# A change to a kernel

A Trainium2 kernel in raw Bass. Each change is traced through the code before it is run; then its result is given, and at the end why.

## The inputs

From the reference program:

~~~python
kernel_name = 'mk_xattn_ffn_d1_seqx_r8_46d9ff'
~~~

The reference program's inputs, by name, type and shape:

~~~text
x: float32 [64, 64, 128]
ctx_2048: float32 [64, 64, 256]
mask_BxS2_fk1: float32 [64, 64]
L0_xattn_W_src: float32 [256, 256]
L0_xattn_b_src: float32 [256]
L0_xattn_W_tgt: float32 [128, 128]
L0_xattn_b_tgt: float32 [128]
L0_xattn_W_out: float32 [128, 256]
L0_xattn_b_out: float32 [128]
L0_ffn_w_gate: float32 [352, 128]
L0_ffn_w_up: float32 [352, 128]
L0_ffn_w_down: float32 [128, 352]
~~~

## The kernel

This version passes the check below. Parts that the changes do not touch are left out, as marked.

~~~python
from contextlib import ExitStack
import concourse.bass as bass
from concourse import mybir
F32 = mybir.dt.float32
BF16 = mybir.dt.bfloat16
ALU = mybir.AluOpType
ACT = mybir.ActivationFunctionType
AX = mybir.AxisListType
P = 128
B, S, D = 64, 64, 128
C = 256
I = 352
H, HD = 8, 16
BLK = 16
TILES = 4
GT = TILES * P
NG = B * S // GT
NT = NG * TILES
PAIRS = H // 2
SUB = PAIRS - 1
IP = 384
NB_X, NB_H = D // BLK, I // BLK
# ... lines 23 to 26 left out
UNITS = NT // 2
LAST_U = UNITS - 1
# ... lines 29 to 32 left out
FLOOR = 1.0 + 2.0 ** -20
MAGIC = 2.0 ** 22
# ... lines 35 to 38 left out
def on(g):
    return 0 <= g < NG
# ... lines 41 to 48 left out
def xattn_ffn(nc, x, ctxT, mask_pairs, mask_rows, WsT, bkvq, WtT, WoT, bo, wg, wu, wd, out):
    with ExitStack() as ctx:
        def sb(name, shape, dt=F32):
            return ctx.enter_context(nc.sbuf_tensor(name, shape, dt))
        def sem(name):
            return ctx.enter_context(nc.semaphore(name))
# ... lines 55 to 58 left out
        head_of = sb("head_of", [P, 2])
        bk_of = sb("bk_of", [P, 2])
# ... lines 61 to 82 left out
        k_bd = [sb(f"k_bd{s}", [P, 2, GT]) for s in range(2)]
# ... lines 84 to 96 left out
        hh = [sb(f"hh{i}", [P, 2 * NB_H, BLK + 1]) for i in range(2)]
        amh = [sb(f"amh{i}", [P, 2 * NB_H]) for i in range(2)]
        ivr = [sb(f"ivr{i}", [P, 2 * NB_H]) for i in range(2)]
        ivh = [sb(f"ivh{i}", [P, 2 * NB_H]) for i in range(2)]
        sch = [sb(f"sch{i}", [P, 2 * NB_H]) for i in range(4)]
        wq_y, wq_a, wq_u = (sb(n, [P, WALL, BLK]) for n in ("wq_y", "wq_a", "wq_u"))
        yh, rh = ([w[:, i * 2 * NB_H:(i + 1) * 2 * NB_H, :] for i in range(2)] for w in (wq_y, wq_u))
# ... lines 104 to 106 left out
        uh = mask_bc[:, 2 * GT + 2 * I:2 * GT + 4 * I].rearrange("p (t i) -> p t i", t=2)
# ... lines 108 to 111 left out
        a_pair = ctx.enter_context(nc.psum_tensor("a_pair", [P, 2, 512], F32))
        bank = {i: ctx.enter_context(nc.psum_tensor(f"bank{i}", [P, 512], F32)) for i in (0, 1, 4, 5, 6, 7)}
        banks = [a_pair[:, i - 2, :] if i in (2, 3) else bank[i] for i in range(8)]
        s_bank, av_bank, o_bank, w0, w1 = banks[0:4], banks[4], banks[5], banks[6], banks[7]
        gu_bank, ah, d_bank, t_bank = (w0, w1, av_bank), a_pair[:, :, 0:I], o_bank, banks[0:2]
        last_av = banks[1]
        at_bank, last_d, next_d = (w0, av_bank), (d_bank, d_bank, d_bank, banks[2]), w1
        ld_x = [sem(f"ld_x{g}") for g in range(NG)]
        ld_c = [sem(f"ld_c{g}") for g in range(NG)]
        ld_m = [sem(f"ld_m{g}") for g in range(NG)]
        ld_ws, ld_wt, ld_b, ld_o, ld_fw, ld_mb0, ld_mb = (
            sem(n) for n in ("ld_ws", "ld_wt", "ld_b", "ld_o", "ld_fw", "ld_mb0", "ld_mb"))
        out_d = [sem(f"out_d{s}") for s in range(2)]
        c_zero, c_id, c_sel, c_head, c_bk, mb_zero, v_zero, hq_zero, w_zero, nm_ok, bo_pe, bo_ok = (
            sem(n) for n in ("c_zero", "c_id", "c_sel", "c_head", "c_bk", "mb_zero", "v_zero", "hq_zero",
                             "w_zero", "nm_ok", "bo_pe", "bo_ok"))
        w_t, w_sb, wam_ok, wup_ok, wiv_ok, wy_ok, wa_ok, wu_ok, wr_ok, wq_ok = (
            sem(n) for n in ("w_t", "w_sb", "wam_ok", "wup_ok", "wiv_ok", "wy_ok", "wa_ok", "wu_ok", "wr_ok", "wq_ok"))
        stat1, aggr1, var1, nm1_ok, rstd1, nb1_ok, xn_ok, xb_ok = (
            sem(n) for n in ("stat1", "aggr1", "var1", "nm1_ok", "rstd1", "nb1_ok", "xn_ok", "xb_ok"))
        pe_xnT, pe_k, pe_q, pe_v, pe_s, pe_mm, pe_T, pe_av, pe_rd, pe_o = (
            sem(n) for n in ("pe_xnT", "pe_k", "pe_q", "pe_v", "pe_s", "pe_mm", "pe_T", "pe_av", "pe_rd", "pe_o"))
        xnT_ok, k_ok, qm_ok, v_ok, mx_ok, p_ok, sum_ok, rd_ok, rb_ok, pT_ok, av_ok, updT_ok, x2_ok = (
            sem(n) for n in ("xnT_ok", "k_ok", "qm_ok", "v_ok", "mx_ok", "p_ok", "sum_ok", "rd_ok", "rb_ok", "pT_ok",
                             "av_ok", "updT_ok", "x2_ok"))
        stat2, aggr2, var2, nm2_ok, rstd2, xn2_ok, am2_ok, sc2_ok, up2_ok, iv2_ok, y2_ok, a2_ok, u2_ok, r2_ok, xq_ok = (
            sem(n) for n in ("stat2", "aggr2", "var2", "nm2_ok", "rstd2", "xn2_ok", "am2_ok", "sc2_ok", "up2_ok",
                             "iv2_ok", "y2_ok", "a2_ok", "u2_ok", "r2_ok", "xq_ok"))
        pe_x0, x0_ok, pe_t, t_ok, pe_g, pe_u, pe_dn = (
            sem(n) for n in ("pe_x0", "x0_ok", "pe_t", "t_ok", "pe_g", "pe_u", "pe_dn"))
        sg_ok, h_ok, amh_ok, ivr_ok, ivh_ok, sch_ok, yh_ok, ah_ok, uh_ok, rh_ok, hq_ok, d_ok = (
            sem(n) for n in ("sg_ok", "h_ok", "amh_ok", "ivr_ok", "ivh_ok", "sch_ok", "yh_ok", "ah_ok",
                             "uh_ok", "rh_ok", "hq_ok", "d_ok"))
        yt_ok, at_ok, ut_ok, rt_ok = (sem(n) for n in ("yt_ok", "at_ok", "ut_ok", "rt_ok"))
        hqt_ok = [sem(f"hqt_ok{t}") for t in range(2)]
        yo_ok = [sem(f"yo_ok{g}") for g in range(NG)]
        x_tiles = x.rearrange("(n p) d -> p n d", p=P)
        out_tiles = out.rearrange("(n p) d -> p n d", p=P)
        cT_halves = ctxT.rearrange("(c p) t -> p c t", p=P)
        t_place = evacuations()
# ... lines 152 to 157 stand in the diff
        def past(eng, semaphore, value):
            if value > 0:
                eng.wait_ge(semaphore, value)
        def load_pairs(eng, p, t, loaded):
            eng.dma_start(mask_b[32 * p:32 * p + 2, t, :].rearrange("b n s -> b (n s)"),
                          mask_pairs[:, t.start * S:t.stop * S]).then_inc(loaded, 16)
        block = ctx.enter_context(nc.Block())
        @block.sync
        def _(sp):
            def load_x(g):
                sp.dma_start(x_all[:, tiles(g), :], x_tiles[:, tiles(g), :]).then_inc(ld_x[g], 16)
            def load_c(g):
                past(sp, pe_v, g - 3)
                sp.dma_start(cT[g % 4][:, :, :], cT_halves[:, :, g * GT:(g + 1) * GT]).then_inc(ld_c[g], 16)
            def load_m(g):
                t = slice(g * GT, (g + 1) * GT)
                sp.dma_start(mask_bc[:, t], mask_rows[:, t].to_broadcast([P, GT])).then_inc(ld_m[g], 16)
            def store(g):
                sp.wait_ge(yo_ok[g], 1)
                sp.dma_start(out_tiles[:, tiles(g), :], y_out[g % 2][:, :, :]).then_inc(out_d[g % 2], 16)
            def store_last(part, t):
                sp.wait_ge(yo_ok[NG - 1], part)
                n = slice(NT - TILES + t.start, NT - TILES + t.stop)
# ... lines 181 to 184 left out
            for p in range(PAIRS // 2):
                load_pairs(sp, p, slice(0, TILES), ld_mb0)
# ... lines 187 to 193 left out
            sp.dma_start(w_all[:, WBLK:WBLK + NB_H, :].rearrange("p n k -> p (n k)"), wd).then_inc(ld_fw, 16)
# ... lines 195 to 212 left out
            store_last(1, slice(0, TILES - 1))
            store_last(2, slice(TILES - 1, TILES))
# ... lines 215 to 217 left out
        def _(pool):
            def rstd1_only(g):
                pool.wait_ge(aggr1, g + 1)
                nc.gpsimd.tensor_scalar(ve1[:, tiles(g)], mv1[:, tiles(g), 1], EPS, 1.0, ALU.add, ALU.mult).then_inc(var1, 1)
                pool.wait_ge(var1, g + 1)
                nc.gpsimd.tensor_tensor(rs1[:, tiles(g)], ve1[:, tiles(g)], minus_half[:, :], ALU.pow).then_inc(rstd1, 1)
            def rstd1_of(g):
                pool.wait_ge(aggr1, g + 1)
                nc.gpsimd.tensor_scalar(ve1[:, tiles(g)], mv1[:, tiles(g), 1], EPS, 1.0, ALU.add, ALU.mult).then_inc(var1, 1)
                nc.gpsimd.tensor_scalar(nm1[:, tiles(g)], mv1[:, tiles(g), 0], -1.0, 0.0, ALU.mult, ALU.add).then_inc(nm1_ok, 1)
# ... lines 228 to 231 left out
                nc.gpsimd.tensor_tensor(nb1[:, tiles(g)], nm1[:, tiles(g)], rs1[:, tiles(g)], ALU.mult).then_inc(nb1_ok, 1)
            def rstd2_of(g):
                pool.wait_ge(aggr2, g + 1)
                nc.gpsimd.tensor_scalar(ve2[:, tiles(g)], mv2[:, tiles(g), 1], EPS, 1.0, ALU.add, ALU.mult).then_inc(var2, 1)
                nc.gpsimd.tensor_scalar(nm2[:, tiles(g)], mv2[:, tiles(g), 0], -1.0, 0.0, ALU.mult, ALU.add).then_inc(nm2_ok, 1)
                pool.wait_ge(var2, g + 1)
                nc.gpsimd.tensor_tensor(rs2[:, tiles(g)], ve2[:, tiles(g)], minus_half[:, :], ALU.pow).then_inc(rstd2, 1)
            def xn2_of(g):
# ... lines 240 to 244 left out
                for j in range(TILES):
                    n = g * TILES + j
                    last = nc.gpsimd.tensor_scalar(xn2[:, j * NB_X:(j + 1) * NB_X, :].rearrange("p n k -> p (n k)"),
                                                   x_all[:, n, :], nm2[:, n:n + 1], rs2[:, n:n + 1], ALU.add, ALU.mult)
                last.then_inc(xn2_ok, 1)
            def scales2_of(g):
                pool.wait_ge(am2_ok, g + 1)
                past(pool, iv2_ok, g)
                nc.gpsimd.tensor_scalar(up2[:, :], am2[:, :], SIXTH_UP, TINY_UP, ALU.mult, ALU.max).then_inc(up2_ok, 1)
                past(pool, xq_ok, g)
                nc.gpsimd.tensor_scalar(sc2[:, :], am2[:, :], -1.0 / 6.0, -TINY, ALU.mult, ALU.min).then_inc(sc2_ok, 1)
            def weights_product(c):
                b = w_thirds[c]
                pool.wait_ge(wr_ok, c + 1)
                nc.gpsimd.tensor_tensor(w_all[:, b, :], wq_u[:, b, :],
                                        wq_nsc[:, b].unsqueeze(2).to_broadcast([P, b.stop - b.start, BLK]),
                                        ALU.mult).then_inc(wq_ok, 1)
            def add_bias(g):
# ... lines 263 to 265 left out
                nc.gpsimd.tensor_tensor(xs, xs, b_out[:, :, :].to_broadcast([P, TILES, D]), ALU.add).then_inc(xb_ok, 1)
# ... lines 267 to 272 left out
            def y_of(g):
                pool.wait_ge(iv2_ok, g + 1)
                past(pool, r2_ok, g)
                nc.gpsimd.tensor_tensor(y2[:, :, :], xn2[:, :, :],
                                        iv2[:, :].unsqueeze(2).to_broadcast([P, TILES * NB_X, BLK]),
                                        ALU.mult).then_inc(y2_ok, 1)
            def xq_of(g):
                pool.wait_ge(r2_ok, g + 1)
                pool.wait_ge(sc2_ok, g + 1)
                nc.gpsimd.tensor_tensor(xq_all[:, tiles(g), :].rearrange("p t (n k) -> p (t n) k", k=BLK),
                                        r2[:, :, :],
                                        sc2[:, :].unsqueeze(2).to_broadcast([P, TILES * NB_X, BLK]),
                                        ALU.mult).then_inc(xq_ok, 1)
# ... lines 286 to 301 left out
            nc.gpsimd.tensor_scalar(neg_mask[:, tiles(0), :], mask_b[:, tiles(0), :], BIG, -BIG,
                                    ALU.mult, ALU.add).then_inc(nm_ok, 1)
# ... lines 304 to 306 left out
            nc.gpsimd.tensor_scalar(neg_mask[:, TILES:, :], mask_b[:, TILES:, :], BIG, -BIG,
                                    ALU.mult, ALU.add).then_inc(nm_ok, 1)
# ... lines 309 to 311 left out
            def attn_step(k):
                g1, g2, g4, g5 = k, k - 1, k - 3, k - 4
# ... lines 314 to 320 left out
                if k == 1:
                    rstd1_of(2)
                    pool.wait_ge(wiv_ok, 1)
                    nc.gpsimd.tensor_tensor(wq_y[:, :, :], w_all[:, :, :],
                                            wq_iv[:, :].unsqueeze(2).to_broadcast([P, WALL, BLK]),
                                            ALU.mult).then_inc(wy_ok, 1)
                if on(g1) and g1 > 1:
                    add_bias(g1)
                if on(g4):
                    y_of(g4)
                if on(g2):
                    expand_reciprocals(g2)
# ... lines 333 to 336 left out
                if on(g1 + 2) and k > 1:
                    rstd1_of(g1 + 2)
# ... lines 339 to 344 left out
            def y_unit(u):
# ... lines 346 to 348 left out
                past(pool, rh_ok, u - 1)
                nc.gpsimd.tensor_tensor(yh[i][:, :, :], hh[i][:, :, 0:BLK],
                                        ivh[i][:, :].unsqueeze(2).to_broadcast([P, 2 * NB_H, BLK]),
                                        ALU.mult).then_inc(yh_ok, 1)
            def h_scales(u):
                pool.wait_ge(amh_ok, u + 1)
                past(pool, hq_ok, u - 3)
                nc.gpsimd.tensor_scalar(sch[u % 4][:, :], amh[u % 2][:, :], -1.0 / 6.0, -TINY,
                                        ALU.mult, ALU.min).then_inc(sch_ok, 1)
            def hq_unit(u):
                i = u % 2
                pool.wait_ge(rh_ok, u + 1)
                pool.wait_ge(sch_ok, u + 1)
                past(pool, pe_t, t_place["h", 2 * u - 3] + 1 if u >= 2 else 0)
                nc.gpsimd.tensor_tensor(hq[i][:, :, 0:I].rearrange("p t (n k) -> p t n k", k=BLK),
                                        rh[i][:, :, :].rearrange("p (t n) k -> p t n k", t=2),
                                        sch[u % 4][:, :].rearrange("p (t n) -> p t n", t=2).unsqueeze(3).to_broadcast(
                                            [P, 2, NB_H, BLK]),
                                        ALU.mult).then_inc(hq_ok, 1)
            def y_tile(t):
                pool.wait_ge(ivh_ok, UNITS)
                pool.wait_ge(h_ok, NT)
                pool.wait_ge(rh_ok, LAST_U - 1)
                b = slice(t * NB_H, (t + 1) * NB_H)
                nc.gpsimd.tensor_tensor(yh[1][:, b, :], hh[1][:, b, 0:BLK],
                                        ivh[1][:, b].unsqueeze(2).to_broadcast([P, NB_H, BLK]), ALU.mult).then_inc(yt_ok, 1)
# ... lines 375 to 381 stand in the diff
                                        sch[u % 4][:, b].unsqueeze(2).to_broadcast([P, NB_H, BLK]),
                                        ALU.mult).then_inc(hq_ok, 1)
            def hq_first_tile():
                pool.wait_ge(rt_ok, 1)
                pool.wait_ge(sch_ok, UNITS)
                pool.wait_ge(pe_t, t_place["h", NT - 5] + 1)
                nc.gpsimd.tensor_tensor(hq[1][:, 0, 0:I].rearrange("p (n k) -> p n k", k=BLK), rh[1][:, 0:NB_H, :],
                                        sch[LAST_U % 4][:, 0:NB_H].unsqueeze(2).to_broadcast([P, NB_H, BLK]),
                                        ALU.mult).then_inc(hqt_ok[0], 1)
            for u in range(UNITS + 2):
                if 0 <= u - 2 < LAST_U - 1:
                    hq_unit(u - 2)
                if u - 2 == LAST_U - 1:
                    hq_tile(0)
                    hq_tile(1)
                if u == 5:
                    xq_of(NG - 2)
                if u < UNITS:
                    h_scales(u)
                if u < LAST_U:
                    y_unit(u)
                if u == LAST_U:
# ... lines 404 to 424 left out
        def _(act):
# ... lines 426 to 442 left out
                        last = nc.scalar.copy(val[s][64 * e:64 * e + 64, :, b, :, HD * e:HD * (e + 1)],
                                              vp[64 * b:64 * b + 64, :, :, e, :])
                last.then_inc(v_ok, 1)
            def av_evac(g):
                act.wait_ge(pe_av, g + 1)
                past(act, updT_ok, g)
                nc.scalar.copy(updU[:, :], (av_bank if g < NG - 1 else last_av)[:, :]).then_inc(av_ok, 1)
            def xnT_evac(g):
                act.wait_ge(pe_xnT, g + 1)
                past(act, pe_o, g - 2)
                nc.scalar.copy(xnT[g % 3][:, :], w0[:, :]).then_inc(xnT_ok, 1)
            def k_evac(g, e):
                act.wait_ge(pe_k, g + 1)
                past(act, pe_s, g - 1)
                act.wait_ge(c_bk, 1)
                evac = nc.scalar.activation(k_bd[g % 2][:, e, :], w1[:, :], ACT.Identity,
                                            bias=bk_of[:, e:e + 1], scale=head_of[:, e:e + 1])
                evac.then_inc(k_ok, 1)
# ... lines 461 to 467 stand in the diff
                act.wait_ge(pe_mm, g * SUB + p + 1)
                past(act, pe_T, n + 1 - 2 * PAIRS)
                past(act, sum_ok, n + 1 - 2 * PAIRS)
                nc.scalar.activation(pr, s_bank[p][:, :], ACT.Exp, scale=float(HD) ** -0.5).then_inc(p_ok, 1)
            def probT_evac(g, p):
                act.wait_ge(pe_T, g * PAIRS + p + 1)
                past(act, pe_av, g)
                nc.scalar.copy(probT[p][:, :, :].rearrange("p j c -> p (j c)"), s_bank[p][:, :]).then_inc(pT_ok, 1)
            def y2_abs(g):
                act.wait_ge(y2_ok, g + 1)
                past(act, r2_ok, g)
                nc.scalar.activation(a2[:, :, :], y2[:, :, :], ACT.Abs, scale=MAGIC).then_inc(a2_ok, 1)
            def weight_evac(c):
                act.wait_ge(w_t, c + 1)
                if c < 2:
                    nc.scalar.copy(guT[:, c, :], av_bank[:, 0:I]).then_inc(w_sb, 1)
                else:
                    nc.scalar.copy(wdT[:, :, :].rearrange("p c n -> p (c n)"), av_bank[:, 0:IP]).then_inc(w_sb, 1)
            def x0_evac():
                act.wait_ge(pe_x0, 1)
                nc.scalar.copy(xqT[0][:, :], w1[:, :]).then_inc(x0_ok, 1)
# ... lines 489 to 496 left out
            for p in range(PAIRS // 2, PAIRS):
                load_pairs(act, p, slice(0, TILES), ld_mb0)
# ... lines 499 to 501 left out
            for p in range(PAIRS):
                load_pairs(act, p, slice(TILES, NT), ld_mb)
            def attn_step(k):
                g1, g2, g3, g4 = k, k - 1, k - 2, k - 3
                if on(g1) and k > 1:
                    normalise1(g1)
                if 0 <= k - 6 < 3:
                    weight_evac(k - 6)
                if on(g2):
                    v_evac(g2)
# ... lines 512 to 515 left out
                    av_evac(g3)
                if on(g1) and k > 0:
                    xnT_evac(g1)
                    if k == 2:
                        act.wait_ge(wy_ok, 1)
                        for b in w_thirds:
                            nc.scalar.activation(wq_a[:, b, :], wq_y[:, b, :], ACT.Abs, scale=MAGIC).then_inc(wa_ok, 1)
                    k_evac(g1, 0)
                if k == NG:
                    x0_evac()
                if on(g2):
                    exp(g2, 0)
                    exp(g2, 1)
                    exp(g2, 2)
                    if k < NG:
                        probT_evac(g2, 0)
                    exp(g2, 3)
                    if k == NG:
                        probT_evac(g2, 0)
# ... lines 535 to 541 stand in the diff
                if on(g4) and g4 < NG - 3:
                    y2_abs(g4)
            for k in range(NG + 1):
                attn_step(k)
            def h_abs(u):
                act.wait_ge(yh_ok, u + 1)
                past(act, rh_ok, u)
                nc.scalar.activation(ah, yh[u % 2][:, :, :].rearrange("p (t n) k -> p t (n k)", t=2), ACT.Abs,
                                     scale=MAGIC).then_inc(ah_ok, 1)
            def xqT_evac(g):
                place = t_place["x", g]
                act.wait_ge(pe_t, place + 1)
                past(act, pe_u, (g - 1) * TILES)
                nc.scalar.copy(xqT[g % 2][:, :], t_bank[place % 2][:, :]).then_inc(t_ok, 1)
            def hT_evac(n):
                place = t_place["h", n]
                act.wait_ge(pe_t, place + 1)
                past(act, pe_dn, n - 1)
                nc.scalar.copy(hT[n % 2][:, :, :].rearrange("p c t -> p (c t)"),
                               t_bank[place % 2][:, 0:IP]).then_inc(t_ok, 1)
            def h_inverse(u):
                act.wait_ge(ivr_ok, u + 1)
                past(act, yh_ok, u - 1)
                nc.scalar.activation(ivh[u % 2][:, :], ivr[u % 2][:, :], ACT.Copy, scale=SIX_DOWN).then_inc(ivh_ok, 1)
            def abs_tile(t):
                act.wait_ge(yt_ok, t + 1)
                act.wait_ge(h_ok, NT)
                nc.scalar.activation(at_bank[t][:, 0:I], yh[1][:, t * NB_H:(t + 1) * NB_H, :].rearrange("p n k -> p (n k)"),
                                     ACT.Abs, scale=MAGIC).then_inc(at_ok, 1)
            def down_evac(g):
                act.wait_ge(pe_dn, (g + 1) * TILES)
                past(act, out_d[g % 2], 16 * (g // 2))
                nc.scalar.copy(y_out[g % 2][:, :, :].rearrange("p t d -> p (t d)"),
                               (d_bank if g == D_BY_ACT[0] else next_d)[:, :]).then_inc(d_ok, 1)
            for m in range(NT + LAG + 1):
                if m >= NT and (m - LAG - 1) % TILES == 0 and (m - LAG - 1) // TILES - 1 in D_BY_ACT:
                    down_evac((m - LAG - 1) // TILES - 1)
                if m < NT:
                    silu(m)
                if m % 2 == 0 and 0 < m < NT:
                    h_inverse(m // 2 - 1)
                if m == 0:
                    y2_abs(NG - 3)
# ... lines 585 to 600 stand in the diff
        @block.vector
        def _(dve):
            nc.vector.memset(calm[:, :], 0.0).then_inc(calm_ok, 1)
            nc.vector.memset(mask_b[:, 0:TILES, :], 0.0).then_inc(mb_zero, 1)
            nc.vector.memset(mask_b[:, TILES:, :], 0.0).then_inc(mb_zero, 1)
            def stats(g, st, mv, st_ok, ag_ok):
                for j in range(TILES):
                    n = g * TILES + j
                    last = nc.vector.bn_stats(st[:, n, :], x_all[:, n, :])
                last.then_inc(st_ok, 1)
                dve.wait_ge(st_ok, g + 1)
                for j in range(TILES):
                    n = g * TILES + j
                    last = nc.vector.bn_aggr(mv[:, n, :], st[:, n, :])
                last.then_inc(ag_ok, 1)
            def stats1(g):
                dve.wait_ge(ld_x[g], 16)
                stats(g, st1, mv1, stat1, aggr1)
            def normalise1(g):
                dve.wait_ge(rstd1, g + 1)
                dve.wait_ge(aggr1, g + 1)
                for j in range(TILES):
                    n = g * TILES + j
                    last = nc.vector.tensor_scalar(xn[g][:, j, :], x_all[:, n, :], mv1[:, n, 0:1], rs1[:, n:n + 1],
                                                   ALU.subtract, ALU.mult)
# ... lines 626 to 629 left out
            def q_masked(g):
# ... lines 631 to 634 left out
                past(dve, pe_s, g - 1)
                nc.vector.scalar_tensor_tensor(out=q_m[g % 2][:, :], in0=w0[:, :], scalar=b_q,
                                               in1=mask_bc[:, g * GT:(g + 1) * GT],
                                               op0=ALU.add, op1=ALU.mult).then_inc(qm_ok, 1)
            def row_max(g, p):
                n = g * PAIRS + p
                dve.wait_ge(pe_s, g + 1)
                past(dve, *((sub_ok, g) if p == SUB else (pe_mm, (g - 1) * SUB + p + 1)))
# ... lines 643 to 645 left out
            def minus_max(g):
                n = g * PAIRS + SUB
                dve.wait_ge(mx_ok, n + 1)
                past(dve, pe_T, n + 1 - 2 * PAIRS)
                past(dve, sum_ok, n + 1 - 2 * PAIRS)
                nc.vector.tensor_tensor(prob[g % 2][SUB][:, :, :].rearrange("r j (e s) -> r (j e) s", s=S),
                                        s_bank[SUB][:, :].rearrange("r (h s) -> r h s", s=S),
                                        mx[SUB][:, :, :].rearrange("r j e -> r (j e)").unsqueeze(2).to_broadcast(
                                            [P, 2 * TILES, S]),
                                        ALU.subtract).then_inc(sub_ok, 1)
            def row_sum(g, p):
                dve.wait_ge(p_ok, g * PAIRS + p + 1)
                past(dve, rd_ok, g)
                nc.vector.tensor_reduce(den[:, :, p, :], prob[g % 2][p][:, :, :].rearrange("r j (e s) -> r j e s", e=2),
                                        AX.X, ALU.add).then_inc(sum_ok, 1)
# ... lines 661 to 664 left out
            def update(g):
# ... lines 666 to 668 left out
                nc.vector.tensor_tensor(updT[:, :], o_bank[:, :], updU[:, :], ALU.mult).then_inc(updT_ok, 1)
            def x2_add(g):
                dve.wait_ge(pe_o, g + 1)
                dve.wait_ge(xb_ok, g + 1)
                xs = x_all[:, tiles(g), :]
                nc.vector.tensor_tensor(xs, o_bank[:, :].rearrange("p (t d) -> p t d", t=TILES), xs, ALU.add).then_inc(x2_ok, 1)
            def block_max(g):
                dve.wait_ge(xn2_ok, g + 1)
                past(dve, up2_ok, g)
                past(dve, sc2_ok, g)
                nc.vector.tensor_reduce(am2[:, :], xn2[:, :, :], AX.X, ALU.max,
                                        apply_absolute_value=True).then_inc(am2_ok, 1)
            def block_reciprocal(g):
                dve.wait_ge(up2_ok, g + 1)
                past(dve, y2_ok, g)
                nc.vector.reciprocal(iv2[:, :], up2[:, :]).then_inc(iv2_ok, 1)
            def s3_round(g):
                dve.wait_ge(a2_ok, g + 1)
                dve.wait_ge(y2_ok, g + 1)
                nc.vector.scalar_tensor_tensor(out=u2[:, :, :], in0=a2[:, :, :], scalar=FLOOR * MAGIC, in1=y2[:, :, :],
                                               op0=ALU.max, op1=ALU.add).then_inc(u2_ok, 1)
                dve.wait_ge(u2_ok, g + 1)
# ... lines 691 to 696 stand in the diff
                nc.vector.tensor_reduce(wq_am[:, :], w_all[:, :, :], AX.X, ALU.max,
                                        apply_absolute_value=True).then_inc(wam_ok, 1)
            def weights_scales():
                dve.wait_ge(wam_ok, 1)
                nc.vector.tensor_scalar(wq_up[:, :], wq_am[:, :], SIXTH_UP, TINY_UP, ALU.mult, ALU.max).then_inc(wup_ok, 1)
                nc.vector.tensor_scalar(wq_nsc[:, :], wq_am[:, :], -1.0 / 6.0, -TINY, ALU.mult, ALU.min).then_inc(wam_ok, 1)
                dve.wait_ge(wup_ok, 1)
                nc.vector.reciprocal(wq_iv[:, :], wq_up[:, :]).then_inc(wiv_ok, 1)
            def weights_round_up(c):
                b = w_thirds[c]
                dve.wait_ge(wy_ok, 1)
                dve.wait_ge(wa_ok, c + 1)
                nc.vector.scalar_tensor_tensor(out=wq_u[:, b, :], in0=wq_a[:, b, :], scalar=FLOOR * MAGIC,
                                               in1=wq_y[:, b, :], op0=ALU.max, op1=ALU.add).then_inc(wu_ok, 1)
            def weights_round_down(c):
                b = w_thirds[c]
                dve.wait_ge(wu_ok, c + 1)
                nc.vector.scalar_tensor_tensor(out=wq_u[:, b, :], in0=wq_a[:, b, :], scalar=FLOOR * MAGIC,
                                               in1=wq_u[:, b, :], op0=ALU.max, op1=ALU.subtract).then_inc(wr_ok, 1)
# ... lines 716 to 719 left out
            nc.vector.tensor_reduce(head_of[:, :], ident[:, :].rearrange("r (q e d) -> r e q d", e=2, d=HD),
                                    AX.XY, ALU.add).then_inc(c_head, 1)
            dve.wait_ge(c_head, 1)
            dve.wait_ge(ld_b, 16)
            nc.vector.tensor_scalar(bk_of[:, :], head_of[:, :], b_k, None, ALU.mult).then_inc(c_bk, 1)
            normalise1(0)
            nc.vector.memset(w_all[64:P, 0:WBLK, :], 0.0).then_inc(w_zero, 1)
            nc.vector.memset(w_all[:, WBLK + NB_H:WALL, :], 0.0).then_inc(w_zero, 1)
            dve.wait_ge(pe_xnT, 1)
            nc.vector.tensor_copy(xnT[0][:, :], w0[:, :]).then_inc(xnT_ok, 1)
            def attn_step(k):
                g1, g2, g3, g4 = k, k - 1, k - 2, k - 3
                if on(g4):
                    x2_add(g4)
                    stats2(g4)
                if on(g2):
                    for p in range(PAIRS):
                        row_max(g2, p)
                if k == 1:
# ... lines 739 to 750 stand in the diff
                    q_masked(g1)
                if k < 2:
                    stats1(k + 1)
                if k == 1:
                    weights_scales()
                if on(g2):
                    for p in range(PAIRS):
                        row_sum(g2, p)
                        if p == 0 and on(g4):
                            block_reciprocal(g4)
                    reciprocals(g2)
                elif on(g4):
                    block_reciprocal(g4)
                if k == 1:
                    dve.wait_ge(bo_pe, 1)
                    dve.wait_ge(ld_o, 32)
                    nc.vector.tensor_tensor(b_out[:, 0, :], o_bank[:, 0:D], b_out[:, 0, :], ALU.add).then_inc(bo_ok, 1)
                    stats1(3)
                if on(g1 + 2) and k > 1:
                    stats1(g1 + 2)
# ... lines 771 to 786 left out
            def h_product(n):
# ... lines 788 to 790 left out
                past(dve, yh_ok, u - 1)
                nc.vector.tensor_tensor(hh[u % 2][:, t * NB_H:(t + 1) * NB_H, 0:BLK],
                                        gu_bank[(2 * n + 1) % 3][:, 0:I].rearrange("p (n k) -> p n k", k=BLK),
                                        sg[n % 2][:, :].rearrange("p (n k) -> p n k", k=BLK), ALU.mult).then_inc(h_ok, 1)
            def h_max(u):
                dve.wait_ge(h_ok, 2 * u + 2)
                dve.wait_ge(pad_ok, 2)
                past(dve, sch_ok, u - 1)
                nc.vector.tensor_reduce(amh[u % 2][:, :], hh[u % 2][:, :, :], AX.X, ALU.max,
                                        apply_absolute_value=True).then_inc(amh_ok, 1)
            def h_reciprocal(u):
                dve.wait_ge(amh_ok, u + 1)
                past(dve, ivh_ok, u - 1)
                nc.vector.reciprocal(ivr[u % 2][:, :], amh[u % 2][:, :]).then_inc(ivr_ok, 1)
            def h_round(u):
                i = u % 2
                dve.wait_ge(ah_ok, u + 1)
                dve.wait_ge(yh_ok, u + 1)
                past(dve, rh_ok, u)
                nc.vector.scalar_tensor_tensor(out=uh, in0=ah, scalar=FLOOR * MAGIC,
                                               in1=yh[i][:, :, :].rearrange("p (t n) k -> p t (n k)", t=2),
                                               op0=ALU.max, op1=ALU.add).then_inc(uh_ok, 1)
                dve.wait_ge(uh_ok, u + 1)
                past(dve, hq_ok, u - 1)
# ... lines 815 to 820 stand in the diff
                nc.vector.tensor_tensor(y_out[g % 2][:, :, :], d_bank[:, :].rearrange("p (t d) -> p t d", t=TILES),
                                        x_all[:, tiles(g), :], ALU.add).then_inc(yo_ok[g], 1)
            def residual_sum(g):
                dve.wait_ge(d_ok, D_BY_ACT.index(g) + 1)
                ys = y_out[g % 2][:, :, :]
                nc.vector.tensor_tensor(ys, ys, x_all[:, tiles(g), :], ALU.add).then_inc(yo_ok[g], 1)
            def residual_last(t):
                dve.wait_ge(pe_dn, NT - TILES + t.stop)
                xs = x_all[:, NT - TILES + t.start:NT - TILES + t.stop, :]
                nc.vector.tensor_tensor(xs, last_d[t.start][:, t.start * D:t.stop * D].rearrange("p (t d) -> p t d", d=D),
                                        xs, ALU.add).then_inc(yo_ok[NG - 1], 1)
            def round_tile(t):
                b = slice(t * NB_H, (t + 1) * NB_H)
                dve.wait_ge(at_ok, t + 1)
                dve.wait_ge(yt_ok, t + 1)
                dve.wait_ge(rh_ok, LAST_U)
                nc.vector.scalar_tensor_tensor(out=uh[:, t, :], in0=at_bank[t][:, 0:I], scalar=FLOOR * MAGIC,
                                               in1=yh[1][:, b, :].rearrange("p n k -> p (n k)"),
                                               op0=ALU.max, op1=ALU.add).then_inc(ut_ok, 1)
                dve.wait_ge(ut_ok, t + 1)
                dve.wait_ge(hq_ok, LAST_U - 1)
                nc.vector.scalar_tensor_tensor(out=rh[1][:, b, :].rearrange("p n k -> p (n k)"), in0=at_bank[t][:, 0:I],
                                               scalar=FLOOR * MAGIC, in1=uh[:, t, :],
                                               op0=ALU.max, op1=ALU.subtract).then_inc(rt_ok, 1)
            def hq_last_tile():
                dve.wait_ge(rt_ok, 2)
                dve.wait_ge(sch_ok, UNITS)
                dve.wait_ge(pe_t, t_place["h", NT - 5] + 1)
                nc.vector.tensor_tensor(hq[1][:, 1, 0:I].rearrange("p (n k) -> p n k", k=BLK), rh[1][:, NB_H:, :],
                                        sch[LAST_U % 4][:, NB_H:].unsqueeze(2).to_broadcast([P, NB_H, BLK]),
                                        ALU.mult).then_inc(hqt_ok[1], 1)
            for m in range(NT + LAG + 2):
                if m < NT:
                    h_product(m)
                if (m - LAG) % TILES == 0 and 0 <= (m - LAG) // TILES - 1 < D_BY_ACT[0]:
# ... lines 856 to 863 stand in the diff
                    hq_last_tile()
                if m % 2 and m < NT:
                    h_max(m // 2)
# ... lines 867 to 875 stand in the diff
                    s3_round(NG - 2)
                if m == 11:
                    stats2(NG - 1)
                if m == 15:
# ... lines 880 to 886 stand in the diff
            residual_last(slice(0, TILES - 1))
            residual_last(slice(TILES - 1, TILES))
        @block.tensor
        def _(pe):
            def bias_of_values():
                pe.wait_ge(ld_o, 32)
                pe.wait_ge(ld_b, 16)
                nc.tensor.matmul(o_bank[:, 0:D], b_v.to_broadcast([P, P]), woT[:, 1, :],
                                 start=True, stop=True).then_inc(bo_pe, 1)
            def scores(g):
                s = g % 2
                pe.wait_ge(nm_ok, 1 if g == 0 else 2)
                pe.wait_ge(c_sel, PAIRS - 1)
                past(pe, pT_ok, g * PAIRS)
                for p in range(PAIRS):
                    r = slice(32 * p, 32 * p + 2)
                    nc.tensor.matmul(s_bank[p][:, :], sel[r, :, :].rearrange("r b s -> r (b s)"),
                                     neg_mask[r, tiles(g), :].unsqueeze(2).to_broadcast([2, TILES, 2, S]),
                                     start=True, stop=False, skip_group_check=True)
                pe.wait_ge(qm_ok, g + 1)
                pe.wait_ge(k_ok, 2 * g + 2)
                for j in range(TILES):
                    for b in range(2):
                        t = slice(j * P + b * S, j * P + (b + 1) * S)
                        for p in range(PAIRS):
                            r = slice(32 * p, 32 * p + 32)
                            last = nc.tensor.matmul(s_bank[p][64 * b:64 * b + 64, j * P:(j + 1) * P],
                                                    q_m[s][r, t], k_bd[s][r, :, t],
                                                    start=False, stop=True, skip_group_check=True)
                last.then_inc(pe_s, 1)
            def minus_max(g, p):
                pe.wait_ge(mx_ok, g * PAIRS + p + 1)
                nc.tensor.matmul(s_bank[p][:, :], neg_ident[:, :],
                                 mx[p][:, :, :].rearrange("r j e -> r (j e)").unsqueeze(2).to_broadcast([P, 2 * TILES, S]),
                                 start=False, stop=True, skip_group_check=True).then_inc(pe_mm, 1)
# ... lines 922 to 952 left out
            def k_project(g):
                pe.wait_ge(ld_ws, 16)
                pe.wait_ge(ld_c[g], 16)
                past(pe, k_ok, 2 * g)
                for c in range(2):
                    last = nc.tensor.matmul(w1[:, :], wsT[:, c, 0:D], cT[g % 4][:, c, :], start=(c == 0), stop=(c == 1))
                last.then_inc(pe_k, 1)
# ... lines 960 to 971 left out
            def out_project(g):
                pe.wait_ge(updT_ok, g + 1)
                for j in range(TILES):
                    t = slice(j * P, (j + 1) * P)
# ... lines 976 to 992 left out
            def x0_transpose():
                pe.wait_ge(xq_ok, 1)
                pe.wait_ge(k_ok, 2 * NG)
                for j in range(TILES):
                    last = nc.tensor.transpose(w1[:, j * P:(j + 1) * P], xq_all[:, j, :], ident[:, :])
# ... lines 998 to 1006 left out
            def gate_up(n):
                g, j = n // TILES, n % TILES
                t = slice(j * P, (j + 1) * P)
# ... lines 1010 to 1023 left out
            def h_transpose(n):
                place, u = t_place["h", n], n // 2
                if u < LAST_U:
                    pe.wait_ge(hq_ok, u + 1 + (n == NT - 3))
# ... lines 1028 to 1035 left out
            def down(n):
                g, j = n // TILES, n % TILES
                pe.wait_ge(t_ok, t_place["h", n] + 1)
                bank = d_bank if g < NG - 2 else next_d if g == NG - 2 else last_d[j]
                if n == NT - 1:
                    pe.wait_ge(rh_ok, LAST_U)
                if j == 0:
                    if g == NG - 1:
                        pe.wait_ge(d_ok, 1)
                    elif g == NG - 2:
                        pe.wait_ge(h_ok, NT - 1)
                    elif g > 0:
                        pe.wait_ge(yo_ok[g - 1], 1)
                    pe.wait_ge(x2_ok, NG)
                    pe.wait_ge(w_sb, 3)
                for c in range(3):
                    last = nc.tensor.matmul(bank[:, j * P:(j + 1) * P], hT[n % 2][:, c, :], wdT[:, c, :],
                                            start=(c == 0), stop=(c == 2))
                last.then_inc(pe_dn, 1)
            def warm_up(count):
# ... lines 1056 to 1062 stand in the diff
                if on(g2):
                    scores(g2)
                if k == 1:
                    v_project(0, 0)
                    v_project(0, 1)
                    k_project(1)
                if on(g3):
                    attend(g3)
                    spread_reciprocals(g3)
                if k == 0:
                    k_project(0)
                    xn_transpose(0)
                    warm_up(8)
                    q_project(0)
                    warm_up(10)
                elif on(g1):
                    xn_transpose(g1)
                    if k > 1:
                        k_project(g1)
                if k == NG:
                    x0_transpose()
# ... lines 1084 to 1093 stand in the diff
                    v_project(g1, 0)
                if on(g2):
                    prob_transpose(g2, 2)
                if k == 1:
# ... lines 1098 to 1106 stand in the diff
                if 0 <= k - 5 < 3:
                    weight_transpose(k - 5)
            for k in range(NG + 1):
                attn_step(k)
            gate_up(0)
            attend(NG - 1)
            for m in range(NT + LAG + 1):
                if 1 <= m < NT:
                    gate_up(m)
                if m == 1:
                    spread_reciprocals(NG - 1)
                if m == 3:
                    out_project(NG - 1)
                if m % TILES == 1 and on(m // TILES + 1):
                    xq_transpose(m // TILES + 1)
                if 0 <= m - LAG < NT:
                    h_transpose(m - LAG)
                if 0 <= m - LAG - 1:
# ... lines 1125 to 1154 left out
~~~

## The check

Each version is built for the chip and then run in the instruction-level simulator with its race detector on. The run must end, and the outputs must be finite and agree with the reference within bounds. A version can fail by a data race, a semaphore race, a deadlock, NaN or inf, wrong values, a read of memory that it has not written, or a refusal by the build. The simulator fills memory that was never written with NaN and refuses most reads of bytes that still belong to an earlier tile.

## Change 1, to the kernel above

~~~diff
--- before.py
+++ after.py
@@ -152,6 +152,7 @@
         pad_ok = sem("pad_ok")
         sub_ok = sem("sub_ok")
         calm_ok = sem("calm_ok")
+        up_tile_ok, round_tile_ok = sem("up_tile_ok"), sem("round_tile_ok")
         w_thirds = (slice(0, WBLK // 2), slice(WBLK // 2, WBLK), slice(WBLK, WALL))
         def tiles(g):
             return slice(g * TILES, (g + 1) * TILES)
@@ -375,7 +376,10 @@
             def hq_tile(t):
                 u = LAST_U - 1
                 b = slice(t * NB_H, (t + 1) * NB_H)
-                pool.wait_ge(rh_ok, u + 1)
+                if t == 0:
+                    pool.wait_ge(round_tile_ok, 1)
+                else:
+                    pool.wait_ge(rh_ok, u + 1)
                 pool.wait_ge(sch_ok, u + 1)
                 pool.wait_ge(pe_t, t_place["h", 2 * u - 3] + 1)
                 nc.gpsimd.tensor_tensor(hq[u % 2][:, t, 0:I].rearrange("p (n k) -> p n k", k=BLK), rh[u % 2][:, b, :],
@@ -461,7 +465,7 @@
             def exp(g, p):
                 n = g * PAIRS + p
                 pr = prob[g % 2][p][:, :, :].rearrange("p j c -> p (j c)")
-                if p == SUB:
+                if p == SUB and g < NG - 1:
                     act.wait_ge(sub_ok, g + 1)
                     nc.scalar.activation(pr, pr, ACT.Exp, scale=float(HD) ** -0.5).then_inc(p_ok, 1)
                     return
@@ -535,7 +539,7 @@
                         nc.scalar.activation(warm[:, :], minus_half[:, :], ACT.Silu)
                     probT_evac(g2, 1)
                     probT_evac(g2, 2)
-                if on(g1) and k > 0:
+                if on(g1) and k > 1:
                     k_evac(g1, 1)
                 if on(g2):
                     probT_evac(g2, 3)
@@ -585,16 +589,16 @@
                     av_evac(NG - 1)
                 if m % TILES == 1 and on(m // TILES + 1):
                     xqT_evac(m // TILES + 1)
-                if m == 8:
-                    y2_abs(NG - 2)
-                if m == 19:
-                    y2_abs(NG - 1)
                 if 0 <= m - LAG < NT:
                     hT_evac(m - LAG)
                 if m == NT:
                     h_inverse(LAST_U)
                 if m % 2 and 0 <= (m - 3) // 2 < LAST_U:
                     h_abs((m - 3) // 2)
+                if m == 8:
+                    y2_abs(NG - 2)
+                if m == 19:
+                    y2_abs(NG - 1)
                 if m == 2 * LAST_U + 3:
                     abs_tile(0)
                     abs_tile(1)
@@ -691,6 +695,11 @@
                 past(dve, xq_ok, g)
                 nc.vector.scalar_tensor_tensor(out=r2[:, :, :], in0=a2[:, :, :], scalar=FLOOR * MAGIC, in1=u2[:, :, :],
                                                op0=ALU.max, op1=ALU.subtract).then_inc(r2_ok, 1)
+            def k_block(g, e):
+                dve.wait_ge(pe_k, g + 1)
+                past(dve, pe_s, g - 1)
+                nc.vector.tensor_scalar(k_bd[g % 2][:, e, :], w1[:, :], head_of[:, e:e + 1], bk_of[:, e:e + 1],
+                                        ALU.mult, ALU.add).then_inc(k_ok, 1)
             def weights_maxima():
                 dve.wait_ge(ld_fw, 16 * 3)
                 dve.wait_ge(w_zero, 2)
@@ -739,12 +748,13 @@
                     normalise1(1)
                 if on(g3):
                     update(g3)
-                if on(g2):
+                if on(g2) and k < NG:
                     minus_max(g2)
                 if on(g4):
                     block_max(g4)
                 if k == 1:
                     weights_maxima()
+                    k_block(1, 1)
                 if k == 2:
                     weights_round_up(0)
                 if on(g1):
@@ -815,6 +825,20 @@
                 nc.vector.scalar_tensor_tensor(out=rh[i][:, :, :].rearrange("p (t n) k -> p t (n k)", t=2), in0=ah,
                                                scalar=FLOOR * MAGIC, in1=uh,
                                                op0=ALU.max, op1=ALU.subtract).then_inc(rh_ok, 1)
+            def h_round_tile(t):
+                u = LAST_U - 1
+                b = slice(t * NB_H, (t + 1) * NB_H)
+                dve.wait_ge(ah_ok, u + 1)
+                dve.wait_ge(yh_ok, u + 1)
+                past(dve, rh_ok, u)
+                nc.vector.scalar_tensor_tensor(out=uh[:, t, :], in0=ah[:, t, :], scalar=FLOOR * MAGIC,
+                                               in1=yh[u % 2][:, b, :].rearrange("p n k -> p (n k)"),
+                                               op0=ALU.max, op1=ALU.add).then_inc(up_tile_ok, 1)
+                dve.wait_ge(up_tile_ok, t + 1)
+                past(dve, hq_ok, u - 1)
+                nc.vector.scalar_tensor_tensor(out=rh[u % 2][:, b, :].rearrange("p n k -> p (n k)"), in0=ah[:, t, :],
+                                               scalar=FLOOR * MAGIC, in1=uh[:, t, :],
+                                               op0=ALU.max, op1=ALU.subtract).then_inc(rh_ok if t else round_tile_ok, 1)
             def residual(g):
                 dve.wait_ge(pe_dn, (g + 1) * TILES)
                 past(dve, out_d[g % 2], 16 * (g // 2))
@@ -856,8 +880,11 @@
                     residual((m - LAG) // TILES - 1)
                 if m == 0:
                     s3_round(NG - 3)
-                if m % 2 == 0 and 0 <= m // 2 - 2 < LAST_U:
+                if m % 2 == 0 and 0 <= m // 2 - 2 < LAST_U - 1:
                     h_round(m // 2 - 2)
+                if m // 2 - 2 == LAST_U - 1 and m % 2 == 0:
+                    h_round_tile(0)
+                    h_round_tile(1)
                 if m == 2 * LAST_U + 4:
                     round_tile(0)
                     round_tile(1)
@@ -867,9 +894,10 @@
                     h_reciprocal(m // 2)
                 if m == 0:
                     update(NG - 1)
+                if m == 3:
+                    block_max(NG - 2)
                 if m == 4:
                     x2_add(NG - 1)
-                    block_max(NG - 2)
                 if m == 6:
                     block_reciprocal(NG - 2)
                 if m == 9:
@@ -880,7 +908,7 @@
                     block_max(NG - 1)
                 if m == 17:
                     block_reciprocal(NG - 1)
-                if m == 20:
+                if m == 21:
                     s3_round(NG - 1)
             for g in D_BY_ACT:
                 residual_sum(g)
@@ -1056,7 +1084,7 @@
                 for _ in range(count):
                     nc.tensor.matmul(av_bank[:, 0:P], calm[:, :], calm[:, :], start=True, stop=True)
             pe.wait_ge(calm_ok, 1)
-            warm_up(62)
+            warm_up(42)
             pe.wait_ge(c_id, 3)
             def attn_step(k):
                 g1, g2, g3 = k, k - 1, k - 2
@@ -1084,10 +1112,14 @@
                 if on(g2):
                     minus_max(g2, 0)
                     minus_max(g2, 1)
+                if k == 1:
+                    bias_of_values()
                 if on(g1) and k > 0:
                     q_project(g1)
                 if on(g2):
                     minus_max(g2, 2)
+                    if k == NG:
+                        minus_max(g2, SUB)
                     prob_transpose(g2, 0)
                     prob_transpose(g2, 1)
                 if on(g1) and k > 0:
@@ -1098,9 +1130,7 @@
                     prob_transpose(0, 3)
                 if on(g1) and k > 0:
                     v_project(g1, 1)
-                if k == 1:
-                    bias_of_values()
-                elif on(g2):
+                if on(g2) and k > 1:
                     prob_transpose(g2, 3)
                 if on(g3):
                     out_project(g3)
~~~

### Trace

**Step 1, the hunks.**
- New semaphores `up_tile_ok`, `round_tile_ok`.
- `hq_tile(0)` waits `round_tile_ok` instead of `rh_ok`.
- `exp(NG-1, SUB)` takes the common branch: reads `s_bank[3]`, waits `pe_mm`.
- ACT drops `k_evac(1, 1)`.
- ACT's `y2_abs(NG-2)` and `y2_abs(NG-1)` move behind `hT_evac`, `h_inverse`, `h_abs` of the same m.
- DVE gains `k_block` (reads `w1`, writes `k_bd`, increments `k_ok`), called at k = 1.
- DVE skips `minus_max(NG-1)`.
- `h_round_tile` replaces `h_round` for unit 14.
- `block_max(NG-2)` moves from m = 4 to 3; `s3_round(NG-1)` from 20 to 21.
- PE: warm-up 62 to 42; `bias_of_values` moves before `q_project(1)`; `minus_max(NG-1, SUB)` is added.

Constants: GT = 512, NG = 8, NT = 32, UNITS = 16, LAST_U = 15.

**Step 2, `k_ok` counts.** Group 0 supplies 2; its call site is left out, but `k_project(1)` waits for 2. At k = 1 ACT's `k_evac(1, 0)` gives one and DVE's `k_block(1, 1)` the other: 4 in total. For k = 2..7 ACT gives two each: 16, which meets `pe.wait_ge(k_ok, 2 * NG)`. Can ACT's group 2 increment stand in for DVE's? `k_evac(2, 0)` waits `pe_k` 3, and `k_project(2)` waits `k_ok` 4 first. No: values 3 and 4 need exactly the two group 1 increments, in either order, and no printed wait stops at 3.

**Step 3, `k_block` data.** `w1*head_of + bk_of` is the same formula as Identity with scale and bias. fp32 PSUM input, SBUF output and two fp32 [P, 1] scalars are legal. `k_bd[1]` is first used here, and e = 1 is separate from e = 0. `bk_of` was written by DVE itself, and `k_block` has no `c_bk` wait; the Trainium skill says the drain does not make a same-engine read-after-write safe. Is it ordered? `pe_k` 2 follows PE's wait for `k_ok` 2, whose ACT increments come from `k_evac`, which waits `c_bk` 1. The chain supplies the order. `head_of` has DVE's own `c_head` wait.

**Step 4, bank `w1`.** ACT's `k_evac(1, 0)` and DVE's `k_block(1, 1)` both wait for `pe_k` 2, and both read `w1`. Nothing printed orders them. The Trainium skill's PSUM page counts even a ScalarE read with a VectorE read of one bank and quadrant as a collision if they coincide. Both are reads, so no byte conflict exists. Would they coincide? DVE first does four `row_max`, `normalise1(1)`, `minus_max(0)` and the long reduction of `w_all` behind `ld_fw` 48; ACT comes to its read after `v_evac(0)` and `xnT_evac(1)`. The DVE read is probably much later, but this is timing, not order. The point stays open as the main risk. The next write, `k_project(2)`, waits for both.

**Step 5, progress at k = 1.** `k_block` needs `k_project(1)`, which PE issues after `scores(0)` and `v_project(0, ...)`, before `xn_transpose(1)` and `q_project(1)`. None of the printed waits on that path needs DVE work behind `k_block`. No cycle.

**Step 6, last group's maxima.** Waits: `exp(7, 3)` asks for `pe_mm` 7*3+3+1 = 25. PE gives 3*8 + 1 = 25, the last from the new call. PE waits `mx_ok` 32, supplied by `row_max(7, 3)`, which waits `sub_ok` 7; DVE's `minus_max` for groups 0..6 gives 7. DVE issues these rows before later k = 8 work. `exp` earlier needed `sub_ok` 8, but it no longer takes that branch for g = 7.

**Step 7, its values.** In `scores`, a start matmul covers the whole bank and later ones accumulate, so bits are set and `neg_ident` times `mx[3]` subtracts the same maximum. `start=False` is right. `prob[1][3]` is now written by ACT with `pe_T` and `sum_ok` at n+1-8 = 24: groups 0..5 complete, which covers group 5's use of that slot. Is `s_bank[3]` overwritten early by `prob_transpose(7, 3)`? Its body is left out; the pairs 0..2 already have ACT reading their bank in the same way, with the same `p_ok` increment.

**Step 8, `bias_of_values`.** It writes `o_bank[:, 0:D]` earlier in k = 1. In the printed code no earlier step uses `o_bank`: warm-up uses `av_bank`, projections `w0` and `w1`. The `v_project` bank is left out. Its inputs have their waits inside the function. DVE's reader waits `bo_pe`. The rewritten condition yields `prob_transpose(g2, 3)` for k = 2..8, with k = 1 kept by the earlier call. Same set.

**Step 9, `h_round_tile`.** m = 32 gives 32//2-2 = 14, once. `h_round` runs 0..13. Tile 0 waits `ah_ok` 15, `yh_ok` 15, `rh_ok` 14, then `up_tile_ok` 1 and `hq_ok` 13; tile 1 uses `up_tile_ok` 2. The slices `uh[:, t, :]` and `ah[:, t, :]` are [P, 352], and b covers 22 blocks of 16: 352. `rh[0]` was last read by `hq_unit(12)`, closed by `hq_ok` 13.

**Step 10, who reads its signals.** `rh_ok` reaches 15 only at tile 1. PE's `down(31)` writes `banks[2]`, which is `ah[:, 0]`, after `rh_ok` 15. Has DVE finished tile 0's reads? The Vector queue is strict FIFO, and tile 1's final op waits `up_tile_ok` 2, so tile 0's final op is an earlier instruction with another between; the same `last.then_inc` scheme carries order. `hq_tile(0)` reads exactly tile 0's `rh`, signalled by `round_tile_ok`. `round_tile` still waits 15 before reusing `uh`.

**Step 11, moved calls.** `block_max(6)` at m = 3 still waits `xn2_ok` 7, `up2_ok` 6, `sc2_ok` 6. Could it now block what produces them? `hq_unit(0)` needs `h_round(0)` at m = 4; a cycle arises only if `xn2_of(6)` stands behind `hq_unit(0)` on Pool. Its place is left out, so this cannot be decided. `s3_round(7)` at m = 21 comes after `h_product(21)`, which needs `yh_ok` 9, and `h_max(10)`, which needs `sch_ok` 9; both precede Pool's u = 9. The place of `xq_of(7)` is left out. `y2_abs(7)` now follows `h_abs(8)`, whose `yh_ok` 9 is Pool's u = 8; DVE's m = 21 call sits later than both. `a2_ok` and `r2_ok` waits travel inside the functions.

**Step 12, warm-up.** Fewer matmuls on `calm` into `av_bank` alter only timing.

**Step 13, weighing.** Counts, slots and values close. The riskiest new access is DVE's read of `w1` beside ACT's read: both follow `pe_k` 2, and the overwrite is closed by `past(pe, k_ok, 2 * g)`. It has no writer in the pair and is likely far apart in time. The unseen Pool order behind `block_max(6)` is a smaller risk. The forecast is that the version passes.

Verdict before the run: it passes the check (chance of passing: 77 in 100).

### Result

The version failed with a data race.

~~~text
PsumBankConflict: PSUM bank conflict (core 0): Activation READ(bank7) and the earlier DVE READ(bank7) both use PSUM bank 7, partitions 0-31, and nothing orders them: the earlier instruction is DVE instruction #43 and engine Activation is only synchronized with DVE instructions through #40.
Prior Instruction I-1440 : DVE TensorScalarPtr wait:S[pe_k]>=2 out=[dt.float32@k_bd1_set+512:[[1024, 128], [1, 512]]] in=[dt.float32@bank7_set:[[512, 128], [1, 512]], dt.float32@head_of_set+1:[[2, 128], [1, 1]], dt.float32@bk_of_set+1:[[2, 128], [1, 1]]] op0=AluOpType.mult reverse0=False op1=AluOpType.add reverse1=False apply_transpose=False is_tensor_scalar_addr=False is_scalar_tensor_tensor=False is_tensor_tensor_scan=False negate_second_output=False  update:S[k_ok]++1
Current Instruction I-654 : ACT Activation wait:S[c_bk]>=1 out=[dt.float32@k_bd1_set:[[1024, 128], [1, 512]]] in=[dt.float32@bank7_set:[[512, 128], [1, 512]], dt.float32@bk_of_set:[[2, 128], [1, 1]], dt.float32@head_of_set:[[2, 128], [1, 1]], 0] func=ActivationFunctionType.Identity  update:S[k_ok]++1
~~~

## Trying a fix

Step 4: `bank7` is `w1`; DVE #43, update `k_ok`, is `k_block(1, 1)`, while ACT I-654 is `k_evac(1, 0)`. Synchronization through #40 excludes #43. `k_block` must wait for `k_ok` 3: two from group 0, one from that ACT read.

~~~diff
--- before.py
+++ after.py
@@ -697,4 +697,5 @@
                                                op0=ALU.max, op1=ALU.subtract).then_inc(r2_ok, 1)
             def k_block(g, e):
+                dve.wait_ge(k_ok, 2 * g + 1)
                 dve.wait_ge(pe_k, g + 1)
                 past(dve, pe_s, g - 1)
~~~

The third increment can only be ACT's, since DVE supplies the fourth after its wait and group 2 is held until `k_ok` 4. The bank reads are therefore ordered. A cycle looks unlikely: `normalise1(1)` precedes `k_block`, and no printed wait before ACT's read needs later DVE work. The unseen Pool order behind the moved `block_max(NG - 2)` remains the main risk, and moderate. Chance of passing: 86 in 100.

The patched version passed the check.

The run confirms that the added wait orders the two reads, and that the check finds no second fault; the patched version was not run on a chip. The patch cures the fault and keeps the change. It gives up the overlap of the two `w1` reads and holds later Vector work behind ACT's read. "`k_block` must wait" is too strong: ACT's `k_evac(1, 0)` could wait for DVE's increment instead. Group 0's two increments come from two calls left out.

## Why change 1 failed

The deciding rule is in both the message and the Trainium skill's PSUM page: two engines on one bank and quadrant must be ordered, ScalarE read with VectorE read included. Before the change ACT read `w1` for both halves, so one queue kept the reads apart.

On a chip, reads that coincide raise `PSUM_COLLISION` and mostly return wrong data. Whether they would coincide here was not run.

The trace in hindsight. Step 4 found the exact pair and then mishandled it. It wrote "Nothing printed orders them", weighed the chance that the reads coincide, and left the point open; step 13 then still named it the riskiest new access but let it pass, because it has "no writer in the pair" and is likely far apart in time. Step 4's guess that the DVE read is "probably much later" was also wrong for this run: the message names the DVE read as the earlier of the two. The check asks for an order, not for a likely distance in time. The line quoted in step 13, `past(pe, k_ok, 2 * g)`, orders only PE's next write after both reads.

Step 2 was right that no printed wait stopped at `k_ok` 3, and that absence was the missing order. Step 10 holds: `up_tile_ok` 2 is raised by tile 1's first op, which stands behind tile 0's final op in the strict FIFO Vector queue, and tile 1's final op waits for it before it raises `rh_ok` to 15. The patched version keeps those lines, so the check accepts them.

To carry over. When one of two accesses to the same PSUM bank and quadrant moves to another engine, even if both are reads, look for a semaphore wait or a chain of waits that orders one after the other; a shared producer wait and a later writer's wait do not order them.
